# A change to a kernel

A Trainium2 kernel in Tile for eight cores. Each change is traced through the code before it is run; then its result is given, and at the end why.

## The inputs

From the reference program:

~~~python
kernel_name = 'mk_seq_preln_d2_jaxref_r8_d94889'
~~~

The reference program's inputs, by name, type and shape, before any split over the cores:

~~~text
L0_attn_x: bfloat16 [8, 256, 128]
L0_attn_Wq: bfloat16 [1024, 128]
L0_attn_Wk: bfloat16 [1024, 128]
L0_attn_Wv: bfloat16 [2048, 128]
L0_attn_Wb: bfloat16 [16, 128]
L0_attn_Wa: bfloat16 [16, 128]
L0_attn_A_log: bfloat16 [16]
L0_attn_dt_bias: bfloat16 [16]
L0_attn_Wo: bfloat16 [128, 2048]
L0_attn_conv_q: bfloat16 [1024, 4]
L0_attn_conv_k: bfloat16 [1024, 4]
L0_attn_conv_v: bfloat16 [2048, 4]
L0_ffn_weight: bfloat16 [128, 128]
L1_attn_wq: bfloat16 [128, 128]
L1_attn_wk: bfloat16 [32, 128]
L1_attn_wv: bfloat16 [32, 128]
L1_attn_wo: bfloat16 [128, 128]
L1_ffn_Wr: bfloat16 [8, 128]
L1_ffn_Wg: bfloat16 [8, 512, 128]
L1_ffn_Wu: bfloat16 [8, 512, 128]
L1_ffn_Wd: bfloat16 [8, 128, 512]
~~~

## The kernel

This version passes the check below.

~~~python
import ml_dtypes
import numpy as np
from concourse import mybir
from concourse.kernels.custom_comms.mesh import tile_mesh_allgather_device, tile_mesh_alltoall_device
import concourse.bass as bass
F32 = mybir.dt.float32
BF = mybir.dt.bfloat16
HF = mybir.dt.float16
ALU = mybir.AluOpType
ACTF = mybir.ActivationFunctionType
AX = mybir.AxisListType
ET = mybir.EngineType
ALL = [list(range(8))]
CORES = ("core_a", "core_b", "hbm")
NEG = -30000.0
def input_shard_spec():
    return {
        "L0_attn_x": (CORES, None, None),
        "L0_attn_Wq": (CORES, None),
        "L0_attn_Wk": (CORES, None),
        "L0_attn_Wv": (CORES, None),
        "L0_attn_Wb": (CORES, None),
        "L0_attn_Wa": (CORES, None),
        "L0_attn_A_log": (CORES,),
        "L0_attn_dt_bias": (CORES,),
        "L0_attn_Wo": (None, CORES),
        "L0_attn_conv_q": (CORES, None),
        "L0_attn_conv_k": (CORES, None),
        "L0_attn_conv_v": (CORES, None),
        "L1_ffn_Wg": (CORES, None, None),
        "L1_ffn_Wu": (CORES, None, None),
        "L1_ffn_Wd": (CORES, None, None),
    }
def _constants():
    p = np.arange(128)
    same = (p[:, None] // 64) == (p[None, :] // 64)
    t = p % 64
    c = {}
    ident = np.eye(128)
    ident64 = (t[:, None] == np.arange(64)[None, :]).astype(float)
    bt = (same & (t[:, None] <= t[None, :])).astype(float)
    bt2 = (same & (t[:, None] > t[None, :])).astype(float)
    ones64 = same.astype(float)
    m1 = (t[:, None] > np.arange(64)[None, :]).astype(float)
    m2 = (t[:, None] <= np.arange(64)[None, :]).astype(float)
    mneg = np.where(np.arange(64)[None, :] < t[:, None], NEG, 0.0)
    lv1 = np.where((t[:, None] % 2 == 1) & (np.arange(64)[None, :] == t[:, None] - 1), -1.0, 0.0)
    lv = []
    for m in (2, 4, 8, 16, 32):
        cols = np.arange(64)
        odd = cols[(cols // m) % 2 == 1]
        lv.append(((t[:, None] // m) == (odd[None, :] // m - 1)).astype(np.uint8))
    cu = np.repeat(np.concatenate(lv, 1), 2, axis=1)
    hones = np.stack([(p < 64), (p >= 64)], 1).astype(float)
    onesc = np.full((128, 1), 1.0 / 128)
    causq = np.where(p[None, :] > p[:, None], NEG, 0.0)
    kmask = np.stack([((p // 8) % 4 == m) for m in range(4)], 1).astype(float)
    gmask = np.stack([((p // 32) == g) for g in range(4)], 1).astype(float) * (8.0 ** -0.5)
    parts = [
        ("ident", ident), ("ident64", ident64), ("bt", bt), ("bt2", bt2), ("m1", m1), ("m2", m2),
        ("mneg", mneg), ("lv1", np.repeat(lv1, 2, axis=1)), ("identp", np.repeat(ident64, 2, axis=1)), ("hones", hones), ("onesc", onesc), ("causq", causq),
    ]
    off, arrs, o = {}, [], 0
    for n, a in parts:
        if a.shape[1] % 2:
            a = np.concatenate([a, np.zeros((128, 1))], 1)
        off[n] = (o, a.shape[1])
        o += a.shape[1]
        arrs.append(a)
    cb = np.concatenate(arrs, 1).astype(ml_dtypes.bfloat16)
    cf = np.concatenate([bt, ones64, kmask, gmask], 1).astype(np.float32)
    offf = {"bt": (0, 128), "ones64": (128, 128), "kmask": (256, 4), "gmask": (260, 4)}
    ch = np.concatenate([ident, ident64], 1).astype(np.float16)
    return cb, off, cf, offf, ch, cu
def bcm(ap, n):
    s = list(ap.shape)
    return ap.unsqueeze(len(s)).broadcast_to(s + [n])
def bci(ap, n):
    s = list(ap.shape)
    return ap.unsqueeze(1).broadcast_to([s[0], n] + s[1:])
def kernel(tc, ins, outs):
    nc = tc.nc
    V, S, G, T, SY = nc.vector, nc.scalar, nc.gpsimd, nc.tensor, nc.sync
    out = outs[0]
    cb_np, offb, cf_np, offf, ch_np, cu_np = _constants()
    NCB = offb["causq"][0]
    cb_d = nc.inline_tensor(cb_np, name="cbt")
    cf_d = nc.inline_tensor(cf_np, name="cft")
    cu_d = nc.inline_tensor(cu_np, name="cut")
    ch_d = nc.inline_tensor(ch_np, name="cht")
    with tc.sbuf_pool(name="sb", bufs=1) as sb, tc.tile_pool(name="wk", bufs=2) as wk:
        pcm = [tc.tile_pool(name="ps", bufs=4, space=bass.MemoryType.PSUM)]
        pool = [pcm[0].__enter__(), ("ps", 4), ("po", 4)]
        def ps(name="ps", dt=F32, k=1):
            tag, bufs = pool[k]
            return pool[0].tile([128, 512 if dt == F32 else 1024], dt, name=name, tag=tag, bufs=bufs)
        def psb(name="psb"):
            return ps(name, BF)
        def psh(name="psh"):
            return ps(name, HF)
        def po_(name="po"):
            return ps(name, F32, 2)
        share = {"P0": "XT", "P1": "WT", "YA": "VKQ1", "dst": "VKQ2", "qg": "kh0", "kx": "kh1", "T0": "VKQ3"}
        for g in range(4):
            share.update({
                          "dg%d" % g: "QD%d" % g, "T1_%d" % g: "KQT%d" % g, "rg%d" % g: "LL%d" % g, "hh%d" % g: "LM%d" % g, "ue%d" % g: "X%d" % g, "acc": "GL0", "egn": "x2p"})
        def t_(shape, dt, name):
            return sb.tile(shape, dt, name=name, tag=share.get(name, name))
        S.preload_act_table_set("natural_log_exp_and_others")
        x_sb = t_([128, 2, 128], BF, "x_sb")
        SY.dma_start(out=x_sb[:], in_=ins["L0_attn_x"][0].rearrange("(i p) d -> p i d", p=128))
        cw = t_([128, 4, 4], BF, "cw")
        S.dma_start(out=cw[:, 2:4, :], in_=ins["L0_attn_conv_v"].rearrange("(i p) d -> p i d", p=128))
        S.dma_start(out=cw[:, 1, :], in_=ins["L0_attn_conv_k"][:, :])
        S.dma_start(out=cw[:, 0, :], in_=ins["L0_attn_conv_q"][:, :])
        wn = t_([128, 4, 128], BF, "wn")
        S.dma_start(out=wn[:, 2:4, :], in_=ins["L0_attn_Wv"].rearrange("(i p) d -> p i d", p=128))
        ch = t_([128, 192], HF, "ch")
        SY.dma_start(out=ch[:], in_=ch_d[:, :])
        SY.dma_start(out=wn[:, 0, :], in_=ins["L0_attn_Wq"][:, :])
        S.dma_start(out=wn[:, 1, :], in_=ins["L0_attn_Wk"][:, :])
        cb = t_([128, cb_np.shape[1]], BF, "cb")
        S.dma_start(out=cb[:, 0:NCB], in_=cb_d[:, 0:NCB])
        lab = t_([4, 128], BF, "lab")
        SY.dma_start(out=lab[0:2, :], in_=ins["L0_attn_Wa"][:, :])
        SY.dma_start(out=lab[2:4, :], in_=ins["L0_attn_Wb"][:, :])
        cf = t_([128, cf_np.shape[1]], F32, "cf")
        SY.dma_start(out=cf[:], in_=cf_d[:, :])
        hc = t_([128, 2], BF, "hc")
        for h in range(2):
            SY.dma_start(out=hc[64 * h:64 * h + 64, 0:1], in_=ins["L0_attn_A_log"][h:h + 1].unsqueeze(0).broadcast_to([64, 1]))
            SY.dma_start(out=hc[64 * h:64 * h + 64, 1:2], in_=ins["L0_attn_dt_bias"][h:h + 1].unsqueeze(0).broadcast_to([64, 1]))
        identh = ch[:, 0:128]
        ident64h = ch[:, 128:192]
        def CB(n):
            o, w = offb[n]
            return cb[:, o:o + w]
        def CF(n):
            o, w = offf[n]
            return cf[:, o:o + w]
        ident = CB("ident")
        ident64 = CB("ident64")
        cu = t_([128, 320], mybir.dt.uint8, "cu")
        SY.dma_start(out=cu[:], in_=cu_d[:, :])
        SY.dma_start(out=cb[:, NCB:], in_=cb_d[:, NCB:])
        egn = t_([128, 2, 4, 128], BF, "egn")
        SY.dma_start(out=egn[:, 0], in_=ins["L1_ffn_Wg"][0].rearrange("(i p) d -> p i d", p=128))
        SY.dma_start(out=egn[:, 1], in_=ins["L1_ffn_Wu"][0].rearrange("(i p) d -> p i d", p=128))
        edn = t_([128, 512], BF, "edn")
        SY.dma_start(out=edn[:], in_=ins["L1_ffn_Wd"][0])
        won = t_([128, 256], BF, "won")
        SY.dma_start(out=won[:], in_=ins["L0_attn_Wo"][:, :])
        ffw = t_([128, 128], BF, "ffw")
        SY.dma_start(out=ffw[:], in_=ins["L0_ffn_weight"][:, :])
        aw = t_([128, 2, 128], BF, "aw")
        SY.dma_start(out=aw[:, 0, :], in_=ins["L1_attn_wq"][:, :])
        SY.dma_start(out=aw[:, 1, :], in_=ins["L1_attn_wo"][:, :])
        akv = t_([64, 128], BF, "akv")
        SY.dma_start(out=akv[0:32, :], in_=ins["L1_attn_wk"][:, :])
        SY.dma_start(out=akv[32:64, :], in_=ins["L1_attn_wv"][:, :])
        wr = t_([8, 128], BF, "wr")
        SY.dma_start(out=wr[:], in_=ins["L1_ffn_Wr"][:, :])
        lnlast, lnact = [None], [None]
        def layernorm(src, name, dt=HF):
            sl = src if isinstance(src, list) else [src[:, i, :] for i in range(2)]
            st = wk.tile([128, 2, 6], F32, name=name + "st")
            mv = wk.tile([128, 2, 2], F32, name=name + "mv")
            rs = wk.tile([128, 2], F32, name=name + "rs")
            xn = t_([128, 2, 128], dt, name + "xn")
            for i in range(2):
                V.bn_stats(out=st[:, i, :], in_=sl[i])
                V.bn_aggr(out=mv[:, i, :], in_=st[:, i, :])
            V.tensor_scalar(rs[:], mv[:, :, 1], 1e-5, None, ALU.add)
            S.activation(rs[:], rs[:], ACTF.Ln)
            lnact[0] = S.activation(rs[:], rs[:], ACTF.Exp, scale=-0.5)
            for i in range(2):
                lnlast[0] = V.tensor_scalar(xn[:, i, :], sl[i], mv[:, i, 0:1], rs[:, i:i + 1], ALU.subtract, ALU.mult)
            return xn
        trl = [None]
        def transp2(xn, name):
            pt = psh(name + "pt")
            xT = t_([128, 256], HF, name + "xT")
            for i in range(2):
                trl[0] = T.transpose(pt[:, 128 * i:128 * i + 128], xn[:, i, :], identh)
            V.tensor_copy(xT[:], pt[:, 0:256])
            return xT
        VKQ = [t_([128, 8, 256], HF, "VKQ%d" % g) for g in range(4)]
        def conv_pe(g, n2, hold):
            pv = (po_ if n2 % 2 else ps)("pv")
            hold.append(pv)
            for u in range(2):
                n = 8 * g + 2 * n2 + u
                b, c = n // 4, n % 4
                for j in range(4):
                    for h in range(2):
                        T.matmul(pv[64 * h:64 * h + 64, 256 * u:256 * u + 256], XT[:, b, 1 + j + 64 * c:65 + j + 64 * c],
                                 WT[:, j, h, :], start=(j == 0), stop=(j == 3))
        si = [None]
        def conv_act(g, n2, hold):
            si[0] = S.activation(VKQ[g][:, 2 * n2:2 * n2 + 2, :], hold[n2][:].rearrange("p (n c) -> p n c", n=2), ACTF.Silu)
        def conv(g):
            hold = []
            for n2 in range(4):
                conv_pe(g, n2, hold)
                with tc.issue_after(di.ins):
                    conv_act(g, n2, hold)
                if n2 == 3:
                    norm(g)
                yield
        DDs, QD, GD = [None] * 4, [None] * 4, [None] * 4
        def decaymats(g):
            gs = slice(8 * g, 8 * g + 8)
            lam = wk.tile([128, 2, 8, 64], HF, name="lam")
            V.tensor_tensor(lam[:, 0], bcm(lab16[:, 0, gs], 64), bci(CB("m1"), 8), ALU.mult)
            V.tensor_tensor(lam[:, 1], bcm(lab16[:, 0, gs], 64), bci(CB("m2"), 8), ALU.mult)
            DL = t_([128, 4, 64, 2], HF, "DL%d" % g)
            DM = t_([128, 8, 64], HF, "DM%d" % g)
            DDs[g] = (DL, DM)
            ii = None
            for k in range(2):
                pd = (po_ if k else ps)("pd")
                T.matmul(pd[:], CB("bt") if k == 0 else CB("bt2"), lam[:, k], start=True, stop=False)
                rhs = bcm(lab16[:, 1, gs], 64) if k == 0 else bci(CB("mneg"), 8)
                T.matmul(pd[:], ident, rhs, start=False, stop=True)
                if k == 0:
                    S.activation(DL[:].rearrange("p a s b -> p a b s"), pd[:].rearrange("p (a b s) -> p a b s", b=2, s=64), ACTF.Exp)
                else:
                    ii = S.activation(DM[:].rearrange("p n s -> p (n s)"), pd[:], ACTF.Exp)
            return ii
        def decaydiag(g):
            gs = slice(8 * g, 8 * g + 8)
            QD[g] = t_([128, 8, 64], HF, "QD%d" % g)
            G.tensor_tensor(QD[g][:], bcm(ex[:, 0, gs], 64), bci(ident64, 8), ALU.mult)
        XT = t_([128, 8, 260], HF, "XT")
        WT = t_([128, 4, 2, 256], HF, "WT")
        mine = t_([128, 260], HF, "mine")
        cwf = t_([128, 4, 4], F32, "cwf")
        wabT = t_([128, 2, 2], BF, "wabT")
        dgs = [t_([128, 4, 128], BF, "dg%d" % i) for i in range(4)]
        with tc.manual_schedule(engines={ET.PE, ET.DVE, ET.Activation}):
            G.memset(mine[:, 0:4], 0.0)
            xn = layernorm(x_sb, "l1")
            pt = psh("pt0")
            for i in range(2):
                trl[0] = T.transpose(pt[:, 128 * i:128 * i + 128], xn[:, i, :], identh)
            V.tensor_copy(mine[:, 4:260], pt[:, 0:256])
            V.tensor_copy(cwf[:], cw[:])
            for i in (2, 3, 1, 0):
                V.tensor_tensor(dgs[i][:], bcm(cwf[:, i, :], 128), bci(identh, 4), ALU.mult)
                pw = ps("pw")
                T.matmul(pw[:], wn[:, i, :], dgs[i][:].rearrange("p j o -> p (j o)"), start=True, stop=True)
                if i >= 2:
                    S.copy(WT[:, :, i - 2, 0:128], pw[:].rearrange("p (j o) -> p j o", j=4))
                else:
                    lo = 192 if i == 0 else 128
                    S.copy(WT[:, :, :, lo:lo + 64], pw[:].rearrange("p (j h o) -> p j h o", j=4, h=2))
            pt = psb("ptab")
            T.transpose(pt[:, 0:4], lab[:], ident[0:4, 0:4])
            V.tensor_copy(wabT[:].rearrange("p h k -> p k h"), pt[:, 0:4].rearrange("p (k h) -> p k h", k=2))
            tile_mesh_allgather_device(tc, XT[:], mine[:], "R p f -> S p R f", replica_groups=ALL)
            pab = ps("pab")
            for n in range(32):
                b, c = n // 4, n % 4
                for h in range(2):
                    T.matmul(pab[64 * h:64 * h + 64, 2 * n:2 * n + 2], XT[:, b, 4 + 64 * c:68 + 64 * c], wabT[:, h, :], start=True, stop=True)
            hcf = t_([128, 2], F32, "hcf")
            V.tensor_copy(hcf[:], hc[:])
            nA = t_([128, 1], F32, "nA")
            S.activation(nA[:], hcf[:, 0:1], ACTF.Exp)
            V.tensor_scalar(nA[:], nA[:], -1.0, None, ALU.mult)
            zz = t_([128, 2, 32], F32, "zz")
            pabv = pab[:, 0:64].rearrange("p (n k) -> p k n", k=2)
            V.tensor_scalar(zz[:, 0, :], pabv[:, 0, :], hcf[:, 1:2], None, ALU.add)
            V.tensor_scalar(zz[:, 1, :], pabv[:, 1, :], -1.0, None, ALU.mult)
            za = t_([128, 2, 32], F32, "za")
            V.scalar_tensor_tensor(za[:], zz[:], -1.0, zz[:], ALU.mult, ALU.min)
            S.activation(za[:], za[:], ACTF.Exp)
            S.activation(za[:], za[:], ACTF.Ln, bias=1.0)
            sp = t_([128, 2, 32], F32, "sp")
            V.scalar_tensor_tensor(sp[:], zz[:], 0.0, za[:], ALU.max, ALU.add)
            la = t_([128, 32], F32, "la")
            V.tensor_scalar(la[:], sp[:, 0, :], nA[:, 0:1], None, ALU.mult)
            lnb = t_([128, 32], F32, "lnb")
            V.tensor_scalar(lnb[:], sp[:, 1, :], -1.0, float(np.log(2.0)), ALU.mult, ALU.add)
            lab16 = t_([128, 2, 32], HF, "lab16")
            V.tensor_scalar(lab16[:, 0, :], la[:], -60000.0, None, ALU.max)
            V.tensor_scalar(lab16[:, 1, :], lnb[:], -60000.0, None, ALU.max)
            pg = ps("pg")
            gg = t_([128, 2, 32], F32, "gg")
            ex = t_([128, 4, 32], F32, "ex")
            hold = []
            conv_pe(0, 0, hold)
            conv_pe(0, 1, hold)
            T.matmul(pg[:, 0:32], CF("bt"), la[:], start=True, stop=True)
            T.matmul(pg[:, 32:64], CF("ones64"), la[:], start=True, stop=True)
            V.tensor_copy(gg[:].rearrange("p a n -> p (a n)"), pg[:, 0:64])
            V.tensor_copy(ex[:, 0, :], gg[:, 0, :])
            V.tensor_tensor(ex[:, 1, :], gg[:, 0, :], lnb[:], ALU.add)
            V.tensor_tensor(ex[:, 2, :], gg[:, 1, :], gg[:, 0, :], ALU.subtract)
            V.tensor_copy(ex[:, 3, :], gg[:, 1, :])
            S.activation(ex[:], ex[:], ACTF.Exp)
            decaydiag(0)
            decaydiag(1)
            conv_act(0, 0, hold)
            conv_act(0, 1, hold)
            for i in (2, 3):
                conv_pe(0, i, hold)
                conv_act(0, i, hold)
            hold = []
            for g in range(4):
                di = decaymats(g)
                conv_pe(1, g, hold)
            for g in range(4):
                conv_act(1, g, hold)
        woT = t_([128, 2, 128], BF, "woT")
        src = t_([128, 8, 2, 128], HF, "src")
        HS = [slice(0, 64), slice(64, 128)]
        I32 = mybir.dt.int32
        def rsqrt8(y, x, g):
            a = wk.tile([128, 8], F32, name="rsa")
            V.tensor_scalar(y.bitcast(I32), x.bitcast(I32), 1, None, ALU.logical_shift_right)
            V.tensor_scalar(y.bitcast(I32), y.bitcast(I32), -1.0, float(0x5F3759DF), ALU.mult, ALU.add)
            for _ in range(2):
                V.tensor_tensor(a[:], y, y, ALU.mult)
                V.scalar_tensor_tensor(a[:], a[:], -0.5, x, ALU.mult, ALU.mult)
                V.scalar_tensor_tensor(y, a[:], 1.5, y, ALU.add, ALU.mult)
        norms = [None] * 4
        lbi = [None]
        LBS = [t_([128, 4, 2, 64, 2], HF, "LB%d" % g) for g in range(4)]
        for g in range(4):
            G.memset(LBS[g][:], 0.0)
        def norm(g):
            gs = slice(8 * g, 8 * g + 8)
            vk = VKQ[g]
            sq = t_([128, 8, 64], BF, "sq%d" % g)
            V.tensor_tensor(sq[:], vk[:, :, 128:192], vk[:, :, 128:192], ALU.mult)
            ssk = t_([128, 8], F32, "ssk%d" % g)
            V.reduce_sum(out=ssk[:], in_=sq[:], axis=AX.X)
            rk = t_([128, 3, 8], F32, "rk%d" % g)
            V.tensor_scalar(ssk[:], ssk[:], 1e-12, None, ALU.max)
            rsqrt8(rk[:, 0, :], ssk[:], g)
            kh = t_([128, 8, 64], HF, "kh%d" % g)
            ksl = vk[:, :, 128:192]
            V.tensor_tensor(kh[:], ksl, bcm(rk[:, 0, :], 64), ALU.mult)
            V.scalar_tensor_tensor(rk[:, 1, :], rk[:, 0, :], -1.0, ex[:, 1, gs], ALU.mult, ALU.mult)
            V.tensor_tensor(rk[:, 2, :], rk[:, 0, :], ex[:, 2, gs], ALU.mult)
            norms[g] = (kh, rk)
        def qa_step(g, QAT):
            pq = po_("pqa")
            for u in range(8):
                for hs in HS:
                    mm(pq[hs, 64 * u:64 * u + 64], VKQ[g][hs, u, 192:256], QD[g][hs, u, :], start=True, stop=True)
            S.copy(QAT[:].rearrange("p n t -> p (n t)"), pq[:])
        lastmm = [None]
        def mm(*args, **kw):
            lastmm[0] = T.matmul(*args, **kw)
        def chain(g):
            gs = slice(8 * g, 8 * g + 8)
            vk = VKQ[g]
            DL, DM = DDs[g]
            kh, rk = norms[g]
            ksl = vk[:, :, 128:192]
            yield
            KQT = t_([128, 8, 2, 64], HF, "KQT%d" % g)
            pt = psh("ptk")
            for u in range(8):
                for hs in HS:
                    T.transpose(pt[hs, 128 * u + 64:128 * u + 128], vk[hs, u, 192:256], ident64h[hs, :])
            for u in range(8):
                for hs in HS:
                    T.transpose(pt[hs, 128 * u:128 * u + 64], kh[hs, u, :], ident64h[hs, :])
            V.tensor_copy(KQT[:].rearrange("p n k t -> p (n k t)"), pt[:])
            yield
            LM = t_([128, 8, 64], HF, "LM%d" % g)
            GL = t_([128, 4, 64, 2], HF, "GL%d" % g)
            GM = t_([128, 8, 64], HF, "GM%d" % g)
            QAT = t_([128, 8, 64], HF, "QAT%d" % g)
            for q in range(2):
                pk = (po_ if q else ps)("pk")
                for u in range(4):
                    for hs in HS:
                        mm(pk[hs, 128 * u:128 * u + 128], KQT[hs, 4 * q + u, 0, :], KQT[hs, 4 * q + u, :, :], start=True, stop=True)
                pkv = pk[:].rearrange("p (a b k t) -> p k a b t", a=2, b=2, k=2)
                S.copy(GL[:, 2 * q:2 * q + 2].rearrange("p a t b -> p a b t"), pkv[:, 0])
                S.copy(GM[:, 4 * q:4 * q + 4].rearrange("p (a b) t -> p a b t", b=2), pkv[:, 1])
            LL = t_([128, 4, 64, 2], HF, "LL%d" % g)
            V.tensor_tensor(LL[:], GL[:], DL[:], ALU.mult)
            LB = LBS[g]
            for h in range(2):
                lbi[0] = G.tensor_copy(LB[HS[h], :, h].rearrange("p a t b -> p a (t b)"), LL[HS[h]].rearrange("p a t b -> p a (t b)"))
            qa_step(g, QAT)
            yield
            Z = t_([128, 4, 64, 2], HF, "Z%d" % g)
            X = t_([128, 4, 64, 2], HF, "X%d" % g)
            def fl(t):
                return t[:].rearrange("p a t b -> p a (t b)")
            def f32(t):
                return t[:].rearrange("p a t b -> p (a t b)").bitcast(F32)
            V.tensor_tensor(fl(X), fl(LL), bci(CB("lv1"), 4), ALU.mult)
            V.tensor_tensor(fl(X), fl(X), bci(CB("identp"), 4), ALU.add)
            V.transpose(f32(Z), f32(X))
            yield
            for lev, m in enumerate((2, 4, 8, 16, 32)):
                zq = Z[:].rearrange("p a (q two m) b -> p a q two (m b)", two=2, m=m)[:, :, :, 1, :]
                zodd = Z[:].rearrange("p a (q two m) b -> p b a q two m", two=2, m=m)[:, :, :, :, 1, :]
                pV = po_("pV")
                for u in range(8):
                    if m == 2:
                        for hs in HS:
                            mm(pV[hs, 32 * u:32 * u + 32], LL[hs, u // 2, :, u % 2], zodd[hs, u % 2, u // 2], start=True, stop=True)
                    else:
                        mm(pV[:, 32 * u:32 * u + 32], LB[:, u // 2, :, :, u % 2], zodd[:, u % 2, u // 2], start=True, stop=True)
                Vs = wk.tile([128, 8, 32], HF, name="Vs%d" % g)
                S.mul(Vs[:].rearrange("p n j -> p (n j)"), pV[:, 0:256], -1.0)
                yield
                pZ = ps("pZ")
                pZv = pZ[:, 0:256].rearrange("p (a j b) -> p a j b", a=4, b=2)
                for u in range(8):
                    for hs in HS:
                        mm(pZv[hs, u // 2, :, u % 2], X[hs, u // 2, :, u % 2], Vs[hs, u, :], start=True, stop=True)
                V.copy_predicated(zq, bci(cu[:, 64 * lev:64 * lev + 64].rearrange("p (q x) -> p q x", x=2 * m), 4), pZ[:, 0:256].rearrange("p (a q x) -> p a q x", a=4, x=2 * m))
                if m < 32:
                    V.transpose(f32(X), f32(Z))
                yield
            kb = t_([128, 8, 64], HF, "kb%d" % g)
            kd = t_([128, 8, 64], HF, "kd%d" % g)
            G.tensor_tensor(kb[:], ksl, bcm(rk[:, 1, :], 64), ALU.mult)
            G.tensor_tensor(kd[:], ksl, bcm(rk[:, 2, :], 64), ALU.mult)
            qsq = t_([128, 8, 64], BF, "qsq%d" % g)
            with tc.issue_after(lbi[0].ins):
                G.tensor_tensor(LM[:], GM[:], DM[:], ALU.mult)
                G.tensor_tensor(qsq[:], KQT[:, :, 1, :], KQT[:, :, 1, :], ALU.mult)
            yield
            WK = t_([128, 8, 64], HF, "WK%d" % g)
            pW = ps("pW")
            for u in range(8):
                for hs in HS:
                    mm(pW[hs, 64 * u:64 * u + 64], kb[hs, u, :], Z[hs, u // 2, :, u % 2], start=True, stop=True)
            S.copy(WK[:].rearrange("p n t -> p (n t)"), pW[:])
            yield
            SS = None
            OT = osq = None
            pend, stage = [], []
            def out_a():
                if not pend:
                    return
                hf, OT, osq = pend.pop(0)
                pR = ps("pR")
                for bb in range(2):
                    for h in range(2):
                        mm(pR[:, 2 * bb + h:2 * bb + h + 1], osq[:, h, bb, :], CB("onesc")[:, 0:1], start=True, stop=True)
                    mm(pR[:, 4 + 2 * bb:6 + 2 * bb], qsq[:, 4 * bb + 2 * hf:4 * bb + 2 * hf + 2, :], CB("hones"), start=True, stop=True)
                rr = wk.tile([128, 2, 4], F32, name="rr%d" % g)
                V.tensor_scalar(rr[:, 1, :], pR[:, 4:8], 1e-12, 1e-6, ALU.max, ALU.mult)
                V.tensor_tensor(rr[:, 0, :], rr[:, 1, :], pR[:, 0:4], ALU.add)
                S.activation(rr[:, 0, :], rr[:, 0, :], ACTF.Ln)
                S.activation(rr[:, 0, :], rr[:, 0, :], ACTF.Exp, scale=-0.5)
                stage.append((hf, OT, rr))
            def out_b():
                if not stage:
                    return
                hf, OT, rr = stage.pop(0)
                pP = ps("pP")
                for bb in range(2):
                    for h in range(2):
                        mm(pP[:, 256 * bb + 128 * h:256 * bb + 128 * h + 128], OT[:, h, bb, :], woT[:, h, :], start=True, stop=True)
                for bb in range(2):
                    tmp = wk.tile([128, 128], F32, name="ptmp%d" % g)
                    S.mul(tmp[:], pP[:, 256 * bb:256 * bb + 128], rr[:, 0, 2 * bb:2 * bb + 1])
                    V.scalar_tensor_tensor(src[:, 2 * g + bb, hf, :], pP[:, 256 * bb + 128:256 * bb + 256], rr[:, 0, 2 * bb + 1:2 * bb + 2], tmp[:], ALU.mult, ALU.add)
            for c in range(4):
                if 0 < c < 3:
                    SA = wk.tile([128, 2, 128], F32, name="SA%d" % g, bufs=1)
                    G.tensor_tensor(SA[:], SS[:], bcm(ex[:, 3, gs].rearrange("p (b c) -> p b c", c=4)[:, :, c], 128), ALU.mult)
                U = wk.tile([128, 2, 128], HF, name="U%d" % g)
                pU = ps("pU")
                for bb in range(2):
                    for hs in HS:
                        mm(pU[hs, 128 * bb:128 * bb + 128], Z[hs, 2 * bb + c // 2, :, c % 2], vk[hs, 4 * bb + c, 0:128], start=True, stop=(c == 0))
                    if c > 0:
                        for hs in HS:
                            mm(pU[hs, 128 * bb:128 * bb + 128], WK[hs, 4 * bb + c, :], SS[hs, bb, :], start=False, stop=True)
                V.tensor_copy(U[:].rearrange("p b d -> p (b d)"), pU[:, 0:256])
                yield
                S2 = None
                if c < 3:
                    S2 = wk.tile([128, 2, 128], HF, name="S2%d" % g)
                    pS = ps("pS")
                    for bb in range(2):
                        for hs in HS:
                            mm(pS[hs, 128 * bb:128 * bb + 128], kd[hs, 4 * bb + c, :], U[hs, bb, :], start=True, stop=True)
                    if c == 0:
                        S.copy(S2[:].rearrange("p b d -> p (b d)"), pS[:, 0:256])
                    else:
                        V.tensor_tensor(S2[:].rearrange("p b d -> p (b d)"), pS[:, 0:256], SA[:].rearrange("p b d -> p (b d)"), ALU.add)
                yield
                if c % 2 == 0:
                    pO = [po_("pO0"), po_("pO1")]
                    OT = wk.tile([128, 2, 2, 128], HF, name="OT%d" % g)
                    osq = wk.tile([128, 2, 2, 128], BF, name="osq%d" % g)
                for h in range(2):
                    hs = HS[h]
                    for bb in range(2):
                        o = 128 * bb + 64 * (c % 2)
                        mm(pO[h][:, o:o + 64], U[hs, bb, :], LM[hs, 4 * bb + c, :], start=True, stop=(c == 0))
                        if c > 0:
                            mm(pO[h][:, o:o + 64], SS[hs, bb, :], QAT[hs, 4 * bb + c, :], start=False, stop=True)
                SS = S2
                if c % 2 == 1:
                    hf = c // 2
                    for h in range(2):
                        V.tensor_copy(OT[:, h].rearrange("p b t -> p (b t)"), pO[h][:, 0:256])
                        S.activation(osq[:, h].rearrange("p b t -> p (b t)"), pO[h][:, 0:256], ACTF.Square)
                    pend.append((hf, OT, osq))
                if c >= 2:
                    yield
                    out_a()
                    if c == 3:
                        yield
                        out_b()
                        yield
                        out_a()
                        yield
                        out_b()
                yield
        def extra():
            pt = psb("ptwo")
            for h in range(2):
                T.transpose(pt[:, 128 * h:128 * h + 128], won[:, 128 * h:128 * h + 128], ident)
            V.tensor_copy(woT[:].rearrange("p h d -> p (h d)"), pt[:, 0:256])
            yield
            for k in range(2):
                pt = psb("pte")
                for i in range(4):
                    T.transpose(pt[:, 128 * i:128 * i + 128], egn[:, k, i, :], ident)
                V.tensor_copy(emine[:, 512 * k:512 * k + 512], pt[:, 0:512])
                yield
            pt = psb("pte")
            for i in range(4):
                T.transpose(pt[:, 128 * i:128 * i + 128], edn[:, 128 * i:128 * i + 128], ident)
            V.tensor_copy(emine[:, 1024:1536], pt[:, 0:512])
        emine = t_([128, 1536], BF, "emine")
        EW = t_([128, 8, 1536], BF, "EW")
        norm(0)
        norm(1)
        decaydiag(2)
        decaydiag(3)
        late = [conv(2), conv(3)]
        ex_ = extra()
        acts = {"2": late[0], "3": late[1], "x": ex_}
        for i, k in enumerate("abcd"):
            acts[k] = chain(i)
        with tc.manual_schedule(engines={ET.PE}):
            for k in "":
                next(acts[k], None)
        for k in "2222a3333abxabcxabcdxabcdxabcdabcdt":
            if k == "t":
                with tc.issue_after(si[0].ins):
                    S.preload_act_table_set("natural_log_exp_and_others")
            else:
                next(acts[k], None)
        live = [acts[k] for k in "abcd"]
        while live:
            live = [c for c in live if next(c, c) is None]
        tile_mesh_allgather_device(tc, EW[:], emine[:], "R p f -> S p R f", replica_groups=ALL)
        dst = t_([128, 8, 256], HF, "dst")
        tile_mesh_alltoall_device(tc, dst[:], src[:].rearrange("p b i d -> p b (i d)"), replica_groups=ALL)
        pcm[0].__exit__(None, None, None)
        pcm[0] = tc.tile_pool(name="ps2", bufs=8, space=bass.MemoryType.PSUM)
        pool[:] = [pcm[0].__enter__(), ("ps", 6), ("po", 2)]
        sgn = t_([128, 128], BF, "sgn")
        S.sign(sgn[:], ffw[:])
        pt = psb("ptf")
        T.transpose(pt[:, 0:128], sgn[:], ident)
        sgT = t_([128, 128], HF, "sgT")
        S.copy(sgT[:], pt[:, 0:128])
        awT = t_([128, 2, 128], BF, "awT")
        pt = psb("pta")
        for i in range(2):
            T.transpose(pt[:, 128 * i:128 * i + 128], aw[:, i, :], ident)
        T.transpose(pt[:, 256:320], akv[:], ident[0:64, 0:64])
        T.transpose(pt[:, 320:328], wr[:], ident[0:8, 0:8])
        S.copy(awT[:].rearrange("p i d -> p (i d)"), pt[:, 0:256])
        kvT = t_([128, 64], HF, "kvT")
        S.copy(kvT[:], pt[:, 256:320])
        wrT = t_([128, 8], BF, "wrT")
        S.copy(wrT[:], pt[:, 320:328])
        wkrep = t_([128, 4, 4, 8], BF, "wkrep")
        G.tensor_copy(wkrep[:], kvT[:, 0:32].rearrange("p (g d) -> p g d", g=4).unsqueeze(2).broadcast_to([128, 4, 4, 8]))
        def warm(n, after):
            dm = ps("dm")
            with tc.issue_after(after.ins):
                for k in range(n):
                    T.matmul(dm[:, 0:128], ident, ident, start=True, stop=True)
        pxs = []
        for i in range(2):
            px = ps("px")
            T.matmul(px[:, 0:128], ident, x_sb[:, i, :], start=True, stop=False)
            for r in range(8):
                T.matmul(px[:, 0:128], ident, dst[:, r, 128 * i:128 * i + 128], start=False, stop=(r == 7))
            pxs.append(px)
        x1 = t_([128, 2, 128], F32, "x1")
        for i in range(2):
            S.copy(x1[:, i, :], pxs[i][:, 0:128])
        xT2 = transp2(layernorm([p[:, 0:128] for p in pxs], "l2"), "l2")
        pf = ps("pf")
        for i in range(2):
            pe = T.matmul(pf[:, 128 * i:128 * i + 128], xT2[:, 128 * i:128 * i + 128], sgT[:], start=True, stop=True)
        x2 = t_([128, 2, 128], F32, "x2")
        warm(22, pe)
        V.tensor_tensor(x2[:].rearrange("p i d -> p (i d)"), pf[:, 0:256], x1[:].rearrange("p i d -> p (i d)"), ALU.add)
        xT3 = transp2(layernorm(x2, "l3"), "l3")
        warm(4, trl[0])
        pq = ps("pq")
        pkk = ps("pkk")
        T.matmul(pq[:, 0:256], awT[:, 0, :], xT3[:], start=True, stop=True)
        T.matmul(pkk[:, 0:256], wkrep[:].rearrange("p g m d -> p (g m d)"), xT3[:], start=True, stop=True)
        pvv = ps("pvv")
        for i in range(2):
            T.matmul(pvv[:, 32 * i:32 * i + 32], xT3[:, 128 * i:128 * i + 128], kvT[:, 32:64], start=True, stop=True)
        qg = t_([128, 4, 256], HF, "qg")
        kx = t_([128, 4, 256], HF, "kx")
        S.mul(qg[:, 0, :], pq[:, 0:256], CF("gmask")[:, 0:1])
        for g in range(4):
            if g == 3:
                k3 = S.mul(kx[:, g, :], pkk[:, 0:256], CF("kmask")[:, g:g + 1])
            else:
                V.tensor_scalar(kx[:, g, :], pkk[:, 0:256], CF("kmask")[:, g:g + 1], None, ALU.mult)
        for g in range(1, 4):
            with tc.issue_after(k3.ins):
                S.mul(qg[:, g, :], pq[:, 0:256], CF("gmask")[:, g:g + 1])
        va = t_([128, 2, 4, 9], HF, "va")
        G.memset(va[:], 1.0)
        V.tensor_copy(va[:, :, :, 0:8], pvv[:, 0:64].rearrange("p (i g d) -> p i g d", i=2, g=4))
        nm = t_([128, 4, 12], F32, "nm")
        P0 = t_([128, 16, 128], HF, "P0")
        P1 = t_([128, 16, 256], HF, "P1")
        T0 = t_([128, 16, 128], HF, "T0")
        T1 = [t_([128, 4, 2, 128], HF, "T1_%d" % g) for g in range(4)]
        def scores(g):
            p0 = ps("sc")
            T.matmul(p0[:], ident, bci(CB("causq"), 4), start=True, stop=False)
            T.matmul(p0[:], qg[:, g, 0:128], kx[:, :, 0:128], start=False, stop=True)
            V.tensor_reduce(out=nm[:, g, 0:4], in_=p0[:].rearrange("p (m k) -> p m k", m=4), axis=AX.X, op=ALU.max, negate=True)
            for m in range(4):
                h = 4 * g + m
                S.activation(P0[:, h, :], p0[:, 128 * m:128 * m + 128], ACTF.Exp, bias=nm[:, g, m:m + 1])
            for m2 in range(2):
                p1 = ps("sc")
                T.matmul(p1[:], qg[:, g, 128:256], kx[:, 2 * m2:2 * m2 + 2, :], start=True, stop=False)
                T.matmul(p1[:].rearrange("p (m k) -> p m k", m=2)[:, :, 128:256], ident, bci(CB("causq"), 2), start=False, stop=True)
                V.tensor_reduce(out=nm[:, g, 4 + 2 * m2:6 + 2 * m2], in_=p1[:].rearrange("p (m k) -> p m k", m=2), axis=AX.X, op=ALU.max, negate=True)
                for u in range(2):
                    h = 4 * g + 2 * m2 + u
                    S.activation(P1[:, h, :], p1[:, 256 * u:256 * u + 256], ACTF.Exp, bias=nm[:, g, 4 + 2 * m2 + u:5 + 2 * m2 + u])
        def flips(g):
            pt = ps("ptp", HF, 2)
            for m in range(4):
                T.transpose(pt[:, 128 * m:128 * m + 128], P0[:, 4 * g + m, :], identh)
            V.tensor_copy(T0[:, 4 * g:4 * g + 4].rearrange("p h q -> p (h q)"), pt[:, 0:512])
            pt = ps("ptp", HF, 2)
            for m in range(4):
                for k in range(2):
                    T.transpose(pt[:, 256 * m + 128 * k:256 * m + 128 * k + 128], P1[:, 4 * g + m, 128 * k:128 * k + 128], identh)
            t1 = T1[g][:].rearrange("p h k q -> p (h k q)")
            if g == 3:
                S.copy(t1[:, 512:1024], pt[:, 512:1024])
                V.tensor_copy(t1[:, 0:512], pt[:, 0:512])
            else:
                V.tensor_copy(t1, pt[:])
        scores(0)
        for g in range(4):
            if g < 3:
                scores(g + 1)
            flips(g)
        rd = t_([128, 2, 16], F32, "rd")
        ctx = t_([128, 2, 128], HF, "ctx")
        for i in range(2):
            pc = ps("pc")
            for h in range(16):
                g = h // 4
                if i == 0:
                    T.matmul(pc[:, 9 * h:9 * h + 9], T0[:, h, :], va[:, 0, g, :], start=True, stop=True)
                else:
                    for k in range(2):
                        T.matmul(pc[:, 9 * h:9 * h + 9], T1[g][:, h % 4, k, :], va[:, k, g, :], start=(k == 0), stop=(k == 1))
            pcv = pc[:, 0:144].rearrange("p (h e) -> p h e", e=9)
            V.reciprocal(rd[:, i, :], pcv[:, :, 8])
            V.tensor_tensor(ctx[:, i, :].rearrange("p (h d) -> p h d", d=8), pcv[:, :, 0:8], bcm(rd[:, i, :], 8), ALU.mult)
        cT = transp2(ctx, "ctx")
        po = ps("po")
        for i in range(2):
            pe = T.matmul(po[:, 128 * i:128 * i + 128], cT[:, 128 * i:128 * i + 128], awT[:, 1, :], start=True, stop=True)
        x3 = t_([128, 2, 128], F32, "x3")
        warm(10, pe)
        V.tensor_tensor(x3[:].rearrange("p i d -> p (i d)"), po[:, 0:256], x2[:].rearrange("p i d -> p (i d)"), ALU.add)
        x3h = t_([128, 2, 128], HF, "x3h")
        G.tensor_copy(x3h[:], x3[:])
        x4n = layernorm(x3, "l4")
        x3T = t_([128, 256], HF, "x3T")
        pt = ps("x3pt", HF, 2)
        for i in range(2):
            tp = T.transpose(pt[:, 128 * i:128 * i + 128], x3h[:, i, :], identh)
        with tc.issue_after(lnact[0].ins):
            S.copy(x3T[:], pt[:, 0:256])
        warm(10, tp)
        xT4 = transp2(x4n, "l4")
        warm(5, trl[0])
        px3 = ps("px3", F32, 2)
        for i in range(2):
            T.matmul(px3[:, 128 * i:128 * i + 128], x3T[:].rearrange("p (t i) -> p i t", i=2)[:, i, :], identh, start=True, stop=True)
        acc = t_([128, 2, 128], F32, "acc")
        S.copy(acc[:].rearrange("p i d -> p (i d)"), px3[:, 0:256])
        x4i = xT4[:].rearrange("p (t i) -> p i t", i=2)
        pl = ps("pl")
        for i in range(2):
            T.matmul(pl[:, 8 * i:8 * i + 8], x4i[:, i, :], wrT[:], start=True, stop=True)
        lg = t_([128, 2, 8], F32, "lg")
        V.tensor_copy(lg[:].rearrange("p i e -> p (i e)"), pl[:, 0:16])
        mx = t_([128, 2, 8], F32, "mx")
        eg = t_([128, 2, 8], F32, "eg")
        mk = t_([128, 2, 8], F32, "mk")
        st = t_([128, 2, 4], F32, "moest")
        cmb = t_([128, 2, 8], F32, "cmb")
        def router():
            for i in range(2):
                V.max(out=mx[:, i, :], in_=lg[:, i, :])
                V.tensor_scalar(eg[:, i, :], lg[:, i, :], mx[:, i, 0:1], None, ALU.subtract)
                S.activation(eg[:, i, :], eg[:, i, :], ACTF.Exp, accum_out=st[:, i, 0:1])
                V.tensor_scalar(mk[:, i, :], lg[:, i, :], mx[:, i, 1:2], None, ALU.is_ge)
                V.tensor_tensor(mk[:, i, :], mk[:, i, :], eg[:, i, :], ALU.mult)
                V.reduce_sum(out=st[:, i, 1:2], in_=mk[:, i, :], axis=AX.X)
                V.scalar_tensor_tensor(st[:, i, 2:3], st[:, i, 0:1], float(np.finfo(np.float32).eps), st[:, i, 1:2], ALU.mult, ALU.add)
                V.reciprocal(st[:, i, 3:4], st[:, i, 2:3])
                V.tensor_scalar(cmb[:, i, :], mk[:, i, :], st[:, i, 3:4], None, ALU.mult)
        router()
        rgs = [t_([128, 512], BF, "rg%d" % k) for k in range(4)]
        hhs_ = [t_([128, 512], BF, "hh%d" % k) for k in range(4)]
        ues = [t_([128, 512], BF, "ue%d" % k) for k in range(4)]
        y = t_([128, 2, 128], BF, "y")
        for e in range(8):
            hhs = []
            for f2 in range(2):
                pgm = ps("pgm")
                for u in range(2):
                    fo = 256 * f2 + 128 * u
                    T.matmul(pgm[:, 256 * u:256 * u + 256], EW[:, e, fo:fo + 128], xT4[:], start=True, stop=True)
                rg = rgs[(2 * e + f2) % 4]
                S.activation(rg[:], pgm[:], ACTF.Relu)
                pum = ps("pum")
                for u in range(2):
                    fo = 256 * f2 + 128 * u
                    T.matmul(pum[:, 256 * u:256 * u + 256], EW[:, e, 512 + fo:512 + fo + 128], xT4[:], start=True, stop=True)
                hh = hhs_[(2 * e + f2) % 4]
                if f2 == 0:
                    V.tensor_tensor(hh[:], pum[:], rg[:], ALU.mult)
                else:
                    ue = ues[e % 4]
                    S.copy(ue[:], pum[:])
                    (G if 1 <= e <= 6 else V).tensor_tensor(hh[:], ue[:], rg[:], ALU.mult)
                hhs.append(hh)
            pa = po_("pacc")
            for i in range(2):
                for f2 in range(2):
                    for u in range(2):
                        fo = 1024 + 256 * f2 + 128 * u
                        T.matmul(pa[:, 128 * i:128 * i + 128], hhs[f2][:, 256 * u:256 * u + 256].rearrange("p (t i) -> p i t", i=2)[:, i, :], EW[:, e, fo:fo + 128],
                                 start=(f2 == 0 and u == 0), stop=(f2 == 1 and u == 1))
            for i in range(2):
                V.scalar_tensor_tensor(y[:, i, :] if e == 7 else acc[:, i, :], pa[:, 128 * i:128 * i + 128], cmb[:, i, e:e + 1], acc[:, i, :], ALU.mult, ALU.add)
        YA = t_([128, 8, 256], BF, "YA")
        tile_mesh_allgather_device(tc, YA[:], y[:].rearrange("p i d -> p (i d)"), "R p f -> S p R f", replica_groups=ALL)
        SY.dma_start(out=out[:, :, :].rearrange("b (p i) d -> p b (i d)", i=2), in_=YA[:])
        pcm[0].__exit__(None, None, None)
~~~

## The check

Each version is built for the chip and then run in the instruction-level simulator with its race detector on. The run must end, and the outputs must be finite and agree with the reference within bounds. A version can fail by a data race, a semaphore race, a deadlock, NaN or inf, wrong values, a read of memory that it has not written, or a refusal by the build. The simulator fills memory that was never written with NaN and refuses most reads of bytes that still belong to an earlier tile. Tile gives a tile its slot at its first write; tiles of one tag take their slots in the order in which the code first writes them, while other ready work may be reordered; a deadlock over slots is found when the kernel is built.

## Change 1, to the kernel above

~~~diff
--- before.py
+++ after.py
@@ -160,6 +160,8 @@
         SY.dma_start(out=akv[32:64, :], in_=ins["L1_attn_wv"][:, :])
         wr = t_([8, 128], BF, "wr")
         SY.dma_start(out=wr[:], in_=ins["L1_ffn_Wr"][:, :])
+        epsc = t_([128, 1], F32, "epsc")
+        V.memset(epsc[:], 1e-5)
         lnlast, lnact = [None], [None]
         def layernorm(src, name, dt=HF):
             sl = src if isinstance(src, list) else [src[:, i, :] for i in range(2)]
@@ -170,8 +172,7 @@
             for i in range(2):
                 V.bn_stats(out=st[:, i, :], in_=sl[i])
                 V.bn_aggr(out=mv[:, i, :], in_=st[:, i, :])
-            V.tensor_scalar(rs[:], mv[:, :, 1], 1e-5, None, ALU.add)
-            S.activation(rs[:], rs[:], ACTF.Ln)
+            S.activation(rs[:], mv[:, :, 1], ACTF.Ln, bias=epsc[:, 0:1])
             lnact[0] = S.activation(rs[:], rs[:], ACTF.Exp, scale=-0.5)
             for i in range(2):
                 lnlast[0] = V.tensor_scalar(xn[:, i, :], sl[i], mv[:, i, 0:1], rs[:, i:i + 1], ALU.subtract, ALU.mult)
@@ -613,17 +614,18 @@
         warm(4, trl[0])
         pq = ps("pq")
         pkk = ps("pkk")
+        T.matmul(pkk[:, 0:256], wkrep[:].rearrange("p g m d -> p (g m d)"), xT3[:], start=True, stop=True)
         T.matmul(pq[:, 0:256], awT[:, 0, :], xT3[:], start=True, stop=True)
-        T.matmul(pkk[:, 0:256], wkrep[:].rearrange("p g m d -> p (g m d)"), xT3[:], start=True, stop=True)
         pvv = ps("pvv")
         for i in range(2):
             T.matmul(pvv[:, 32 * i:32 * i + 32], xT3[:, 128 * i:128 * i + 128], kvT[:, 32:64], start=True, stop=True)
         qg = t_([128, 4, 256], HF, "qg")
         kx = t_([128, 4, 256], HF, "kx")
-        S.mul(qg[:, 0, :], pq[:, 0:256], CF("gmask")[:, 0:1])
-        for g in range(4):
+        for g in (2, 0, 1, 3):
             if g == 3:
-                k3 = S.mul(kx[:, g, :], pkk[:, 0:256], CF("kmask")[:, g:g + 1])
+                k3 = S.mul(qg[:, 0, :], pq[:, 0:256], CF("gmask")[:, 0:1])
+            elif g == 2:
+                S.mul(kx[:, g, :], pkk[:, 0:256], CF("kmask")[:, g:g + 1])
             else:
                 V.tensor_scalar(kx[:, g, :], pkk[:, 0:256], CF("kmask")[:, g:g + 1], None, ALU.mult)
         for g in range(1, 4):
@@ -738,6 +740,16 @@
         hhs_ = [t_([128, 512], BF, "hh%d" % k) for k in range(4)]
         ues = [t_([128, 512], BF, "ue%d" % k) for k in range(4)]
         y = t_([128, 2, 128], BF, "y")
+        def down(e, hhs):
+            pa = po_("pacc")
+            for i in range(2):
+                for f2 in range(2):
+                    for u in range(2):
+                        fo = 1024 + 256 * f2 + 128 * u
+                        T.matmul(pa[:, 128 * i:128 * i + 128], hhs[f2][:, 256 * u:256 * u + 256].rearrange("p (t i) -> p i t", i=2)[:, i, :], EW[:, e, fo:fo + 128],
+                                 start=(f2 == 0 and u == 0), stop=(f2 == 1 and u == 1))
+            for i in range(2):
+                V.scalar_tensor_tensor(y[:, i, :] if e == 7 else acc[:, i, :], pa[:, 128 * i:128 * i + 128], cmb[:, i, e:e + 1], acc[:, i, :], ALU.mult, ALU.add)
         for e in range(8):
             hhs = []
             for f2 in range(2):
@@ -752,22 +764,17 @@
                     fo = 256 * f2 + 128 * u
                     T.matmul(pum[:, 256 * u:256 * u + 256], EW[:, e, 512 + fo:512 + fo + 128], xT4[:], start=True, stop=True)
                 hh = hhs_[(2 * e + f2) % 4]
-                if f2 == 0:
+                if f2 == 0 or e == 7:
                     V.tensor_tensor(hh[:], pum[:], rg[:], ALU.mult)
                 else:
                     ue = ues[e % 4]
                     S.copy(ue[:], pum[:])
                     (G if 1 <= e <= 6 else V).tensor_tensor(hh[:], ue[:], rg[:], ALU.mult)
                 hhs.append(hh)
-            pa = po_("pacc")
-            for i in range(2):
-                for f2 in range(2):
-                    for u in range(2):
-                        fo = 1024 + 256 * f2 + 128 * u
-                        T.matmul(pa[:, 128 * i:128 * i + 128], hhs[f2][:, 256 * u:256 * u + 256].rearrange("p (t i) -> p i t", i=2)[:, i, :], EW[:, e, fo:fo + 128],
-                                 start=(f2 == 0 and u == 0), stop=(f2 == 1 and u == 1))
-            for i in range(2):
-                V.scalar_tensor_tensor(y[:, i, :] if e == 7 else acc[:, i, :], pa[:, 128 * i:128 * i + 128], cmb[:, i, e:e + 1], acc[:, i, :], ALU.mult, ALU.add)
+            if e:
+                down(e - 1, prev)
+            prev = hhs
+        down(7, prev)
         YA = t_([128, 8, 256], BF, "YA")
         tile_mesh_allgather_device(tc, YA[:], y[:].rearrange("p i d -> p (i d)"), "R p f -> S p R f", replica_groups=ALL)
         SY.dma_start(out=out[:, :, :].rearrange("b (p i) d -> p b (i d)", i=2), in_=YA[:])
~~~

### Trace

1. The diff, in order.
 - Hunk 1 adds the SBUF tile `epsc` [128,1] F32, under its own tag, and `V.memset(epsc[:], 1e-5)`.
 - Hunk 2, in `layernorm`, drops the DVE add into `rs` and gives the `Ln` activation `mv[:, :, 1]` as input and `epsc[:, 0:1]` as bias.
 - Hunk 3 swaps the `pkk` and `pq` matmuls (tag "ps", 6 buffers) and rewrites the loop that fills `kx` and `qg[:, 0, :]`; `k3` now names another instruction.
 - Hunk 4 adds `down(e, hhs)`, holding the down matmuls into `pacc` (tag "po", 2 buffers) and the accumulation into `acc` or `y`.
 - Hunk 5 takes the direct DVE multiply for `e == 7`, and issues `down(e - 1, prev)` one expert late, with `down(7, prev)` after the loop.

2. Hunk 1. Who writes `epsc` before its first read? The memset covers [128,1], all 128 partitions, one 4-byte word each. It stands before the first `layernorm(x_sb, "l1")` in the code, and the read on ScalarE is a tracked cross-engine dependency on the tile. Space grows by one small tile. Closed by `V.memset(epsc[:], 1e-5)`.

3. Hunk 2. The old pair computed Ln(var + 1e-5). The Trainium skill's ScalarE page gives `out = func(scale * in + bias)`, with the bias allowed as a [128,1] per-partition operand, so the value is Ln(var + 1e-5) again. The input `mv[:, :, 1]` has shape [128,2] with step 2 elements, and the output `rs` is [128,2]. `mv` is F32 in SBUF and written by both `bn_aggr` calls, i = 0 and i = 1. `rs` is now first written by ScalarE rather than VectorE. Its next reader is `Exp` in place, then the DVE subtract-multiply. `lnact[0]` is still the `Exp`. The removed DVE add was the only intermediate between `bn_aggr` and `Ln`; the dependency now runs from `bn_aggr` to `Ln` directly through `mv`. No fault here.

4. Hunk 3, matmul order. Could the swap invert slots? `pq` and `pkk` are one bank each under "ps". The first write of `pkk` now precedes that of `pq`, then `pvv`; the slot follows the first write, so `pkk` simply takes the earlier one. All three wait only on releases of earlier tiles, such as the `warm` banks and `pf`, whose readers come before. Each is a single group with `start=True, stop=True` in its own bank. `wkrep` is filled by GpSimd from `kvT` before this point. Nothing cycles.

5. Hunk 3, the loop, run by hand over `for g in (2, 0, 1, 3)`.
 - First trip, g = 2: `g == 3` is false; `elif g == 2:` holds, so `S.mul(kx[:, g, :], pkk[:, 0:256], CF("kmask")[:, g:g + 1])` writes `kx[:, 2, :]`.
 - Second trip, g = 0: the else branch, `V.tensor_scalar(kx[:, g, :], ...)`, writes `kx[:, 0, :]`.
 - Third trip, g = 1: the else branch writes `kx[:, 1, :]`.
 - Last trip, g = 3: `k3 = S.mul(qg[:, 0, :], pq[:, 0:256], CF("gmask")[:, 0:1])` writes `qg[:, 0, :]`, and nothing else.
 The old version wrote `kx[:, 3, :]` in the g = 3 branch by `k3 = S.mul(kx[:, g, :], ...)`. The old separate line for `qg[:, 0, :]` is removed and its work sits in the g = 3 branch instead. The following loop, `for g in range(1, 4)`, writes `qg` 1, 2 and 3 after `k3`. So `qg` is complete: 0, 1, 2, 3. `kx` has 0, 1, 2.

6. Does another line write `kx[:, 3, :]`? The name `kx` occurs in its `t_` call, in this loop, and in `scores`, where it is only a moving operand. No other writer exists under that name.

7. Is the row read? In `scores(0)`: `T.matmul(p0[:], qg[:, g, 0:128], kx[:, :, 0:128], start=False, stop=True)` takes all four m, hence `kx[:, 3, 0:128]`. The p1 loop with m2 = 1 takes `kx[:, 2:4, :]`, all 256 columns of row 3. This repeats for g = 0 to 3, with no condition around it.

8. What do those bytes hold? `share` gives "kx" the tag "kh1". `kh1` itself is [128,8,64] HF, 8·64·2 = 1024 bytes per partition. `kx` is [128,4,256] HF, 4·256·2 = 2048 bytes. The slot is the maximum, 2048 bytes, in a pool with `bufs=1`. Row 3 is at bytes 1536 to 2047 of the slot. The earlier tenant covered bytes 0 to 1023 only. Only `kh1` and `kx` use the tag, so the last 512 bytes were written by neither tile. The read is of memory never written, which the simulator fills with NaN. The first such read is in `scores(0)`, in the p0 matmul. If it were let through, the NaN would enter columns 384 to 511 of `p0`, the maximum and the exponentials of head m = 3, and then `ctx`. The origin is the unwritten read.

9. Hunk 3, `k3`. With `issue_after(k3.ins)`, the three later `S.mul` calls queue behind the `qg[:, 0, :]` multiply, on the same engine and earlier in code. No cycle arises.

10. Hunk 4 and 5, the buffers. `hh` index is (2e + f2) % 4: e = 0 uses 0 and 1; e = 1 uses 2 and 3; e = 2 uses 0 and 1. `down(0, prev)` is issued in trip e = 1 after the writes of slots 2 and 3, and before e = 2 rewrites 0 and 1. Middle trip e = 4 writes 0 and 1, then `down(3)` reads 2 and 3. Last trip e = 7 writes 2 and 3, `down(6)` reads 0 and 1, and `down(7, prev)` reads 2 and 3. `prev` is first set at the end of trip 0 and first used at e = 1, guarded by `if e:`. So every expert is summed once, in order 0 to 7, and only e = 7 writes `y`.

11. `pacc` banks: two buffers of tag "po", each released after its two DVE reads, with no reader that depends on a later allocation. Within one bank, the i = 0 group ends before the i = 1 group starts with its own `start`, on disjoint columns; the Trainium skill's PSUM page says a cleared bit only matters to a group still accumulating, and group 0 is finished. Safe.

12. `if f2 == 0 or e == 7:` at e = 7 multiplies `pum` in PSUM by `rg` in SBUF on VectorE. There is one PSUM input, which the Trainium skill's PSUM page allows. `hh` is BF in SBUF. This holds.

13. Weighing. The epsilon bias, the matmul swap and the delayed down projection all trace through. The loop rewrite drops the only writer of `kx[:, 3, :]`, and `scores(0)` reads it on every schedule, from 512 bytes per partition that nothing wrote. The forecast is a read of never-written memory, met at the first score matmul; a NaN further on would only be its consequence.

Verdict before the run: it reads memory that it has not written, or goes out of bounds (chance of passing: 3 in 100).

### Result

The version read memory that it had not written, or went out of bounds.

~~~text
concourse.bass_interp.WorkerFailure: Worker process crashed during simulation: 1 (exit code 1), 2 (exit code 1), 3 (exit code 1), 4 (exit code 1), 5 (exit code 1), 6 (exit code 1), 7 (exit code 1), 8 (exit code 1)
Worker 1 raised RuntimeError: Attempt to read data for sbuf tensor kx_2607 (id: 258) accessed memory that's partially uninitialized
(The other workers' errors are in this exception's `raised`, and on stderr.)
~~~

## Trying a fix

Steps 5 to 8 found this fault: `kx_2607`, which worker 1 reports as partially uninitialized, is the tile `kx`, whose row `kx[:, 3, :]` lost its writer when the g == 3 branch became `k3 = S.mul(qg[:, 0, :], ...)`. That branch needs the VectorE multiply back beside it.

~~~diff
--- before.py
+++ after.py
@@ -625,4 +625,5 @@
             if g == 3:
                 k3 = S.mul(qg[:, 0, :], pq[:, 0:256], CF("gmask")[:, 0:1])
+                V.tensor_scalar(kx[:, g, :], pkk[:, 0:256], CF("kmask")[:, g:g + 1], None, ALU.mult)
             elif g == 2:
                 S.mul(kx[:, g, :], pkk[:, 0:256], CF("kmask")[:, g:g + 1])
~~~

The loop now writes rows 2, 0, 1 and 3 of `kx`, each 256 columns, before `scores(0)` reads all four; `qg` row 0 still comes from `k3`. The added line reads one PSUM operand, `pkk`, adds no tile and makes no cycle. A fault in the later `down` calls could have been hidden, but the `hh` indices and the two `pacc` buffers trace through, so a pass is likely. Chance of passing: 94 in 100.

The patched version passed the check.

The run confirms that the added `V.tensor_scalar` line cures the fault; the patched version was not run on a chip. It adds no order beyond the new write and gives up no part of the change. The cause says the branch "needs the VectorE multiply back", but before the change row 3 was written on ScalarE, by `k3 = S.mul(kx[:, g, :], ...)`. The epsilon bias, the matmul swap and `down` passed only together, so none is proven alone.

## Why change 1 failed

The rule, from the check's own text and the refusal, is that every byte of a tile that a plain matmul reads must have been written by the version. Before the change, the g = 3 branch kept it for these lines: `k3` was then the write of `kx[:, 3, :]`, so naming `k3` and filling the row were one instruction. A chip would be harmed too: by the code, the fourth masked copy of the keys would be whatever SBUF held, and the head m = 3 of each group would be wrong.

The trace in hindsight. The forecast was right. Steps 5 to 8 decided it, and their counts hold. Step 6 leaves out one place where the name stands, the key "kx" in `share`, which writes nothing. Step 4 has a slip that changes nothing: `pvv` holds two groups, one matmul for each `i`, not a single one, and the `warm` banks have no reader at all. The result settles the doubt in step 8 about whether the simulator refuses the read or lets NaN through: it refuses. The patched version keeps the epsilon bias, the swapped matmuls and the delayed `down`, so the conclusions of steps 2 to 4 and 10 to 12 agree with its pass in the simulator, though no run tested one of them alone. The trace named no second fault, and the pass showed none.

To carry over. When a loop over slices is reordered and its branches reassigned, list for each trip which slice is written, add the tile's writes outside the loop, and compare that list with the slices that later reads take.
